# A change to a kernel

A Trainium2 kernel in raw Bass. Each change is traced through the code before it is run; then its result is given, and at the end why.

## The inputs

From the reference program:

~~~python
kernel_name = 'mk_macaron_d4_jaxref_r8_cdd0c4'
~~~

The reference program's inputs, by name, type and shape:

~~~text
L0_attn_x: float32 [16, 256, 128]
L0_attn_wq: float32 [128, 128]
L0_attn_bq: float32 [128]
L0_attn_wk: float32 [128, 128]
L0_attn_bk: float32 [128]
L0_attn_wv: float32 [128, 128]
L0_attn_bv: float32 [128]
L0_attn_wo: float32 [128, 128]
L0_attn_bo: float32 [128]
L0_ffn_router_w: float32 [128, 8]
L0_ffn_router_b: float32 [8]
L0_ffn_w1: float32 [8, 128, 1024]
L0_ffn_b1: float32 [8, 1024]
L0_ffn_w2: float32 [8, 512, 128]
L0_ffn_b2: float32 [8, 128]
L1_attn_Wq: float32 [128, 128]
L1_attn_Wk: float32 [128, 128]
L1_attn_Wv: float32 [128, 128]
L1_attn_Wo: float32 [128, 128]
L1_attn_bo: float32 [128]
L1_ffn_router_w: float32 [64, 128]
L1_ffn_w_gate: float32 [64, 128, 96]
L1_ffn_w_up: float32 [64, 128, 96]
L1_ffn_w_down: float32 [64, 96, 128]
L1_ffn_ws_gate_up: float32 [128, 192]
L1_ffn_ws_down: float32 [96, 128]
L2_attn_W_Q: float32 [128, 1024]
L2_attn_W_K: float32 [128, 1024]
L2_attn_W_V: float32 [128, 1024]
L2_attn_W_fc: float32 [1024, 128]
L2_attn_gamma: float32 [128]
L2_attn_beta: float32 [128]
L2_ffn_Wr: float32 [48, 128]
L2_ffn_W1: float32 [48, 4, 128, 128]
L2_ffn_b1: float32 [48, 4, 128]
L2_ffn_W2: float32 [48, 4, 128, 32]
L2_ffn_b2: float32 [48, 4, 32]
L3_attn_W_q: float32 [128, 128]
L3_attn_W_k: float32 [128, 128]
L3_attn_W_v: float32 [128, 128]
L3_attn_W_o: float32 [128, 128]
L3_ffn_w1_w: float32 [512, 128]
L3_ffn_w1_s: float32 [512]
L3_ffn_w2_w: float32 [512, 128]
L3_ffn_w2_s: float32 [512]
L3_ffn_h1_w: float32 [512, 512]
L3_ffn_h1_s: float32 [512]
L3_ffn_h2_w: float32 [512, 512]
L3_ffn_h2_s: float32 [512]
L3_ffn_w3_w: float32 [128, 512]
L3_ffn_w3_s: float32 [128]
~~~

## The kernel

This version passes the check below. Parts that the changes do not touch are left out, as marked.

~~~python
from contextlib import ExitStack, contextmanager
import concourse.bass as bass
from concourse import mybir
F32 = mybir.dt.float32
BF16 = mybir.dt.bfloat16
U32 = mybir.dt.uint32
ALU = mybir.AluOpType
ACT = mybir.ActivationFunctionType
AX = mybir.AxisListType
P = 128
D = 128
B, N = 16, 256
TOKENS = B * N
TILES = TOKENS // P
CT = 4
CW = CT * P
CHUNKS = TILES // CT
class Signal:
    def __init__(self, sem, ahead):
        self.sem = sem
        self.ahead = ahead
    def past(self, n):
        return n + 1 + self.ahead
class Stage:
# ... lines 25 to 32 left out
    def sig(self, name, ahead=0):
        s = Signal(self.ctx.enter_context(self.nc.semaphore(self.prefix + name)), ahead)
        self.made.append(s)
        return s
# ... lines 37 to 39 left out
    def reset_pool_dmas(self, pool):
        nums = [s.sem.num for s in self.pools]
        pool.dma_reset(range(min(nums), max(nums) + 1))
    def sb(self, name, shape, dt=F32):
        return self.ctx.enter_context(self.nc.sbuf_tensor(self.prefix + name, shape, dt))
    def ps(self, name, shape, dt=F32):
        return self.ctx.enter_context(self.nc.psum_tensor(self.prefix + name, shape, dt))
    def ready(self):
        nums = [s.sem.num for s in self.made]
        self.nc.sync.sem_clear(range(min(nums), max(nums) + 1))
        if self.pools:
            nums = [s.sem.num for s in self.pools]
# ... lines 52 to 62 left out
class Core:
    def __init__(self, nc, ctx, inputs, out):
# ... lines 65 to 67 left out
        def sb(name, shape, dt=F32):
            return ctx.enter_context(nc.sbuf_tensor(name, shape, dt))
# ... lines 70 to 75 left out
        self.ident = sb("ident", [P, P])
# ... lines 77 to 80 left out
        self.xnt = sb("xnt", [P, 2, CW])
        self.all_xn = sb("all_xn", [P, TILES, D])
        self.rows_dram = nc.dram_tensor("rows_dram", (TOKENS, D), F32, kind="Internal").ap()
        self.table_dram = nc.dram_tensor("table_dram", (TOKENS + 64, D + 68), F32, kind="Internal").ap()
        self.acc_dram = nc.dram_tensor("acc_dram", (4 * (TOKENS + 64), D), F32, kind="Internal").ap()
# ... lines 86 to 91 stand in the diff
    s.tp_banks = tp_banks
    s.xn_ready = s.sig("xn_ready")
    s.tp_ready = s.sig("tp_ready", 2)
    s.xnt_ready = s.sig("xnt_ready", 2)
    s.scale_ready = s.sig("scale_ready")
    s.var_ready = s.sig("var_ready")
    s.tp = s.ps("tp", [P, tp_banks, CW])
def ln_scales_dve(dve, core, s, ln_eps=1e-5):
# ... lines 100 to 115 left out
def ln_scales_pool(pool, core, s, chunks=range(CHUNKS)):
# ... lines 117 to 120 left out
def ln_dve(dve, core, s, c, u, copied=None):
# ... lines 122 to 127 left out
        last = dve.tensor_scalar(core.xn[:, u, j, :], core.x[:, bass.ds(t, 1), :],
                                 core.mean[:, bass.ds(t, 1)], core.rstd[:, bass.ds(t, 1)],
                                 ALU.subtract, ALU.mult)
    last.then_inc(s.xn_ready.sem, 1)
def ln_pe(pe, core, s, c, u):
    pe.wait_ge(s.xn_ready.sem, s.xn_ready.past(c))
    pe.wait_ge(s.xnt_ready.sem, s.xnt_ready.past(c - s.tp_banks))
    for j in range(CT):
        last = pe.transpose(s.tp[:, u % s.tp_banks, j * P:(j + 1) * P], core.xn[:, u, j, :], core.ident[:, :])
    last.then_inc(s.tp_ready.sem, 1)
def ln_act(act, core, s, c, u):
    act.wait_ge(s.tp_ready.sem, s.tp_ready.past(c))
    act.activation(core.xnt[:, u, :], s.tp[:, u % s.tp_banks, :], ACT.Copy).then_inc(s.xnt_ready.sem, 1)
def new_sums_dve(dve, core, c, tiles=range(CT)):
    for j in tiles:
        t = c * CT + j
        last = dve.bn_stats(core.sums[:, bass.ds(t, 1), :], core.x[:, bass.ds(t, 1), :])
    return last
def each_pair(eng, first, last, body):
    assert first % 2 == 0 and last % 2 == 0
    with eng.Fori(first // 2, last // 2) as pair:
# ... lines 149 to 156 left out
HEADS = 16
# ... lines 158 to 179 left out
        self.after = s.sb("after", [P, TILES], BF16)
# ... lines 181 to 183 left out
def l0_ffn(core, held, load):
# ... lines 185 to 190 left out
    with stage(nc) as s:
# ... lines 192 to 271 left out
        y_done = s.sig("y_done")
# ... lines 273 to 348 left out
        def _(dve):
# ... lines 350 to 377 left out
            for c in range(CHUNKS):
# ... lines 379 to 385 left out
                dve.tensor_tensor(rows(logits, c * CT, CT), yp[:, 0:CT * EXPERTS].rearrange("p (t e) -> p t e", e=EXPERTS),
                                  rb[:, :].unsqueeze(1).to_broadcast([P, CT, EXPERTS]), ALU.add).then_inc(logits_kept.sem, 1)
# ... lines 388 to 444 left out
            dve.tensor_tensor(slot_id[:, :, 1, :], slot_hot[:, :, :],
                              held.after[:, :].unsqueeze(2).to_broadcast([P, TILES, SLOTS]), ALU.mult).then_inc(tile_ids.sem, 1)
# ... lines 447 to 478 left out
            def add(i):
                dve.wait_ge(y_done.sem, y_done.past(i))
                xi = xg[:, bass.ds(i, 1), 0:D]
                dve.tensor_tensor(xi, yp[:, 0:P].unsqueeze(1), xi, ALU.add).then_inc(y_taken.sem, 1)
# ... lines 483 to 500 left out
        def _(act):
            for c in range(CHUNKS):
                ln_act(act, core, s, c, c % 2)
            def fill_xs(i, u, half, more):
                act.wait_ge(gathered[u].sem, half * 16 + 16 * (more + 1))
# ... lines 506 to 509 left out
            def keep_xst(i, u):
                act.wait_ge(xt_done.sem, xt_done.past(i))
                act.activation(xst[:, u, :], xt, ACT.Copy).then_inc(xst_kept.sem, 1)
# ... lines 513 to 516 left out
            act.activation(slot_id[:, :, 0, :], slot_hot[:, :, :], ACT.Copy, scale=held.part[:, 0:1]).then_inc(part_ids.sem, 1)
# ... lines 518 to 523 left out
            def body(i, u, before, after, half):
# ... lines 525 to 531 left out
                act.activation(ht[:, u, :, :], htp[:, u, :, :], ACT.Copy, scale=0.5).then_inc(ht_kept.sem, 1)
# ... lines 533 to 542 left out
        def _(pe):
# ... lines 544 to 546 left out
            for c in range(CHUNKS):
                if c + 1 < CHUNKS:
                    ln_pe(pe, core, s, c + 1, 1 - c % 2)
                pe.wait_ge(s.xnt_ready.sem, s.xnt_ready.past(c))
# ... lines 551 to 574 left out
            def turn(i, u):
                pe.wait_ge(xs_ready.sem, xs_ready.past(i))
                pe.wait_ge(xst_kept.sem, xst_kept.past(i - 1))
                pe.transpose(xt, xs[:, u, 0:D], core.ident[:, :]).then_inc(xt_done.sem, 1)
# ... lines 579 to 610 left out
def l0_attn(core):
    nc, w = core.nc, core.w
    NT = N // P
# ... lines 614 to 617 left out
    with stage(nc) as s:
# ... lines 619 to 637 left out
        ot = s.sb("ot", [P, NT, P])
# ... lines 639 to 646 left out
        filled = s.sig("filled")
# ... lines 648 to 651 left out
        xnt_ready = s.sig("xnt_ready")
# ... lines 653 to 659 left out
        o_ready = s.sig("o_ready")
        o_turned = s.sig("o_turned")
        ot_kept = s.sig("ot_kept")
        y_done = s.sig("y_done")
        x_added = s.sig("x_added")
# ... lines 665 to 755 left out
            def add(b):
                xs = rows(core.x, b * NT, NT)
                dve.wait_ge(y_done.sem, y_done.past(b))
                dve.tensor_tensor(xs, xs, back[:, 1, :, :], ALU.add).then_inc(x_added.sem, 1)
                dve.drain()
                for t in range(NT):
                    dve.bn_stats(core.sums[:, bass.ds(b * NT + t, 1), :], core.x[:, bass.ds(b * NT + t, 1), :])
# ... lines 763 to 823 left out
        def _(pe):
# ... lines 825 to 851 left out
            def out_product(b):
                pe.wait_ge(ot_kept.sem, ot_kept.past(b))
                for t in range(NT):
                    pe.matmul(back[:, 1, t, :], ot[:, t, :], wo[:, :], start=True, stop=False)
                    last = pe.matmul(back[:, 1, t, :], ones_b[:, :], bias3[:, 3 * P:4 * P], start=False, stop=True)
                last.then_inc(y_done.sem, 1)
# ... lines 858 to 884 left out
def l1_ffn(core):
    nc, w = core.nc, core.w
    EXPERTS, _, F = w["L1_ffn_w_gate"].shape
    CAP = 64
    PAIRS = EXPERTS // 2
    TOP = 8
    RING = 4
    HALF = TILES // 2
    ROUNDS = CAP // TOP
    GROUP = 4
# ... lines 895 to 899 left out
    with stage(nc) as s:
# ... lines 901 to 955 left out
        tp = s.ps("tp", [P, 2, CW])
# ... lines 957 to 969 left out
        xnt_ready = s.sig("xnt_ready")
# ... lines 971 to 998 left out
        y_done = s.sig("y_done")
# ... lines 1000 to 1097 left out
        def _(dve):
# ... lines 1099 to 1195 left out
            pairs = lambda t: t[:, :].rearrange("p (n u) -> p u n", u=2)
# ... lines 1197 to 1237 left out
        def _(act):
# ... lines 1239 to 1250 left out
            def exp(c):
                act.wait_ge(shifted.sem, shifted.past(c))
                here = table_rows[:, c * CT:(c + 1) * CT, D:D + EXPERTS]
# ... lines 1254 to 1388 left out
def l1_attn(core):
# ... lines 1390 to 1392 left out
    with stage(nc) as s:
# ... lines 1394 to 1398 left out
        kn = s.sb("kn", [P, CT, P])
        qt = s.sb("qt", [P, CT, P])
# ... lines 1401 to 1421 left out
        y_done = s.sig("y_done")
        x_added = s.sig("x_added", 1)
# ... lines 1424 to 1434 left out
        def _(dve):
# ... lines 1436 to 1443 left out
            def invert(c, u):
                dve.wait_ge(exp_done.sem, exp_done.past(2 * c + 1))
                dve.reciprocal(ksum[:, u, :], ksum[:, u, :])
                dve.reciprocal(qsum[:, u, :], qsum[:, u, :])
                dve.drain()
                dve.tensor_scalar(ksum[:, u, :], ksum[:, u, :], CTX_SCALE, None, ALU.mult)
# ... lines 1450 to 1512 left out
        def _(pe):
# ... lines 1514 to 1533 left out
            def body(c, u, ahead=2):
# ... lines 1535 to 1562 left out
                last.then_inc(y_done.sem, 1)
# ... lines 1564 to 1568 left out
def l2_ffn(core, held=None):
# ... lines 1570 to 1572 left out
    CAP = int(1.5 * TOKENS / EXPERTS)
# ... lines 1574 to 1576 left out
    LANES = 32
# ... lines 1578 to 1585 left out
    with stage(nc) as s:
# ... lines 1587 to 1608 left out
        before = s.sb("before", [P, CAP // 2])
# ... lines 1610 to 1636 left out
        tp = s.ps("tp", [P, 2, CW])
# ... lines 1638 to 1644 left out
        filled = s.sig("filled")
# ... lines 1646 to 1651 left out
        xnt_ready = s.sig("xnt_ready")
# ... lines 1653 to 1671 left out
        y_done = s.sig("y_done")
# ... lines 1673 to 1684 left out
        def _(sp):
# ... lines 1686 to 1692 left out
            sp.wait_ge(filled.sem, 1)
# ... lines 1694 to 1711 left out
            def move(g):
                sp.wait_ge(best_found.sem, best_found.past(g))
                sp.dma_start(other[0:LANES, :, :], lists[LANES:2 * LANES, :, :]).then_inc(moved.sem, 16)
                sp.dma_start(other[2 * LANES:3 * LANES, :, :], lists[3 * LANES:P, :, :]).then_inc(moved.sem, 16)
            def move2(g):
                sp.wait_ge(sorted_ready.sem, sorted_ready.past(g))
                sp.dma_start(other2[:, :, :], merge[2 * LANES:3 * LANES, 1, :, :]).then_inc(moved2.sem, 16)
            move(0)
            move2(0)
            for n in range(EXPERTS - RING):
                sp.wait_ge(y_done.sem, y_done.past(n))
# ... lines 1723 to 1734 left out
        def _(pool):
            ln_scales_pool(pool, core, s, range(2))
            pool.memset(zero[:, :, :], 0.0).then_inc(filled.sem, 1)
# ... lines 1738 to 1744 left out
            def gather(n):
                if n in (0, LANES):
                    pool.wait_ge(index_ready.sem, index_ready.past(n // LANES))
# ... lines 1748 to 1768 left out
        def _(dve):
# ... lines 1770 to 1815 left out
            def sort_step(j):
                n = 3 * LANES
                far = CAP // 2 >> j
                def half(buf, field, side):
# ... lines 1820 to 1861 left out
            def place(g):
                dve.wait_ge(slots_turned.sem, slots_turned.past(g))
                first, count = GROUPS[g]
                here = slice(first, first + count)
# ... lines 1866 to 1902 left out
            for q in range(4):
                dve.wait_ge(acc_loaded[q].sem, 32)
                c8 = slice(q * 8, (q + 1) * 8)
# ... lines 1906 to 1910 left out
        def _(act):
            act.wait_ge(wr_turned.sem, 1)
            act.activation(wr[:, 0:EXPERTS], lp[:, 0, 0:EXPERTS], ACT.Copy)
            act.activation(wr[:, EXPERTS:2 * LANES], lp[:, 0, 0:2 * LANES - EXPERTS], ACT.Copy)
            act.activation(b1[:, :, :], lp[:, 1, 0:S * EXPERTS].rearrange("p (j e) -> p j e", e=EXPERTS), ACT.Copy).then_inc(wr_kept.sem, 1)
            def keep_logits(i):
                act.wait_ge(routed.sem, routed.past((i // 2 + 1) * CHUNKS - 2 + i % 2))
                act.activation(lt[:, i // 2, i % 2, :], lp[:, i, :], ACT.Copy).then_inc(logits_kept.sem, 1)
            for c in range(CHUNKS):
                act.wait_ge(tp_ready.sem, tp_ready.past(c))
                act.activation(xnt[:, c, :], tp[:, c % 2, :], ACT.Copy).then_inc(xnt_ready.sem, 1)
            for i in range(4):
                keep_logits(i)
            if held:
                for (m, ob, _, _), loaded in zip(held.mats, raw_loaded):
                    act.wait_ge(loaded.sem, 32)
                    for o in range(ob):
                        last = act.activation(raw[m][:, o, :], raw[m][:, o, :], ACT.Copy, scale=scl[m][:, o:o + 1])
                    last.then_inc(raw_scaled.sem, 1)
                n = 0
                for m, ob, width, half in held.mats:
                    for o in range(ob if width > P else 1):
                        act.wait_ge(raw_turned.sem, raw_turned.past(n))
                        to = held.wt[m][:, 0, :].rearrange("p (q i) -> p q i", q=4) if width == P else held.wt[m][:, :, o * P:(o + 1) * P]
                        act.activation(to, hu[:, n % 2, :].rearrange("p (q i) -> p q i", q=4), ACT.Copy, scale=half).then_inc(wt_kept.sem, 1)
# ... lines 1936 to 1939 left out
            def turn(n):
# ... lines 1941 to 1943 left out
                act.activation(xgt[:, n % 2, :], tp[:, 0, 0:P], ACT.Copy).then_inc(xt_kept.sem, 1)
            def gelu(n):
                u = n % 2
                act.wait_ge(h_done.sem, h_done.past(n))
                if n >= 2:
                    act.wait_ge(y_done.sem, y_done.past(n - 2))
# ... lines 1950 to 1952 left out
            def keep(n):
                u = n % 2
                if n in (0, LANES):
                    act.wait_ge(index_ready.sem, index_ready.past(n // LANES))
                act.wait_ge(y_done.sem, y_done.past(n))
                if n >= RING:
                    act.wait_ge(added[u].sem, 16 * ((n - RING) // 2 + 1))
                act.activation(yo[:, n % RING, :].rearrange("p (j c) -> p j c", j=S),
                               lp[:, u, :].rearrange("p (j c) -> p j c", j=S)[:, :, 0:K], ACT.Copy,
# ... lines 1962 to 1974 left out
        def _(pe):
            pe.wait_ge(w_loaded.sem, 32)
            pe.transpose(lp[:, 0, 0:EXPERTS], wr_raw[:, :], core.ident[0:EXPERTS, 0:EXPERTS])
            for j in range(S):
                last = pe.transpose(lp[:, 1, j * EXPERTS:(j + 1) * EXPERTS], b1_raw[:, j * P:(j + 1) * P], core.ident[0:EXPERTS, 0:EXPERTS])
            last.then_inc(wr_turned.sem, 1)
            def turn_x(c):
                pe.wait_ge(xn_ready.sem, xn_ready.past(c))
                if c >= 2:
                    pe.wait_ge(xnt_ready.sem, xnt_ready.past(c - 2))
                for j in range(CT):
                    last = pe.transpose(tp[:, c % 2, j * P:(j + 1) * P], core.all_xn[:, c * CT + j, :], core.ident[:, :])
                last.then_inc(tp_ready.sem, 1)
            def route(g, c):
                lanes = slice(c // 2 * LANES, (c // 2 + 1) * LANES)
                pe.matmul(lp[lanes, 2 * g + c % 2, :], wr[:, g * LANES:(g + 1) * LANES], xnt[:, c, :],
# ... lines 1991 to 1993 left out
            for c in range(CHUNKS):
                if c + 1 < CHUNKS:
                    turn_x(c + 1)
                pe.wait_ge(xnt_ready.sem, xnt_ready.past(c))
# ... lines 1998 to 2000 left out
            def turn_slots(g):
                pe.wait_ge(listed.sem, listed.past(g))
                for a in range(2):
                    last = pe.transpose(slots(g)[:, a, :], final[:, a, :], core.ident[0:LANES, 0:LANES])
                last.then_inc(slots_turned.sem, 1)
            if held:
                n = 0
                for k, (m, ob, width, _) in enumerate(held.mats):
                    pe.wait_ge(raw_scaled.sem, raw_scaled.past(k))
                    for o in range(ob if width > P else 1):
                        pe.wait_ge(wt_kept.sem, wt_kept.past(n - 2))
                        for q in range(4):
                            block_of = raw[m][:, q, :] if width == P else raw[m][:, o, q * P:(q + 1) * P]
                            last = pe.transpose(hu[:, n % 2, q * P:(q + 1) * P], block_of, core.ident[:, :])
# ... lines 2015 to 2022 left out
            def turn(n):
# ... lines 2024 to 2026 left out
                pe.transpose(tp[:, 0, 0:P], xg[:, n % RING, :], core.ident[:, :]).then_inc(xt_done.sem, 1)
# ... lines 2028 to 2036 left out
            def down(n):
# ... lines 2038 to 2044 left out
                pe.matmul(lp[:, u, :].rearrange("p (j c) -> p j c", j=S)[:, :, 0:K], ones_b[:, :],
                          b2[:, n, :].rearrange("p (j c) -> p j c", j=S), start=False, stop=True).then_inc(y_done.sem, 1)
# ... lines 2047 to 2057 left out
def l2_attn(core):
    nc, w = core.nc, core.w
    HV = 64
    PAIRS = w["L2_attn_W_Q"].shape[1] // P
    HALVES = PAIRS * P // CW
    PH = CW // P
# ... lines 2064 to 2069 stand in the diff
        wk = s.sb("wk", [P, PAIRS * P])
        wv = s.sb("wv", [P, PAIRS * P])
        wfc = s.sb("wfc", [P, PAIRS, P])
        gamma = s.sb("gamma", [P, P])
        beta = s.sb("beta", [P, P])
# ... lines 2075 to 2083 stand in the diff
        rm = s.sb("rm", [P, NT, 2])
        rv = s.sb("rv", [P, NT])
        rd = s.sb("rd", [P, NT])
        power = s.sb("power", [P, NT])
        pj = s.ps("pj", [P, 2, CW])
        kn = s.ps("kn", [P, 4, CW])
        y = s.ps("y", [P, 2, NT, P])
        w_loaded = s.sig("w_loaded")
        vectors_loaded = s.sig("vectors_loaded")
        filled = s.sig("filled")
        projected = s.sig("projected")
# ... lines 2095 to 2105 stand in the diff
        rd_ready = s.sig("rd_ready")
        s.ready()
        block = s.ctx.enter_context(nc.Block())
        @block.sync
        def _(sp):
            for t, m in ((wq, "W_Q"), (wk, "W_K"), (wv, "W_V")):
                sp.dma_start(t[:, :], w[f"L2_attn_{m}"]).then_inc(w_loaded.sem, 16)
# ... lines 2113 to 2122 stand in the diff
                pool.wait_ge(rv_ready.sem, rv_ready.past(b))
# ... lines 2124 to 2141 stand in the diff
                    dve.tensor_scalar(r[:, i, t, :], core.x[:, bass.ds(j, 1), :], core.mean[:, bass.ds(j, 1)],
                                      core.rstd[:, bass.ds(j, 1)], ALU.subtract, ALU.mult)
                dve.drain()
                dve.wait_ge(y_done.sem, y_done.past(n))
                dve.tensor_tensor(r[:, i, :, :], r[:, i, :, :], y[:, i, :, :], ALU.add).then_inc(x_added.sem, 1)
                dve.drain()
                for t in range(NT):
                    dve.bn_stats(rs[:, t, :], r[:, i, t, :])
                dve.drain()
                for t in range(NT):
                    dve.bn_aggr(rm[:, t, :], rs[:, t, :])
                dve.drain()
                dve.tensor_scalar(rv[:, :], rm[:, :, 1], 1e-5, None, ALU.add).then_inc(rv_ready.sem, 1)
                dve.wait_ge(rd_ready.sem, rd_ready.past(n))
                for t in range(NT):
                    dve.tensor_scalar(r[:, i, t, :], r[:, i, t, :], rm[:, t, 0:1], rd[:, t:t + 1], ALU.subtract, ALU.mult)
                dve.drain()
                for v, op in ((gamma, ALU.mult), (beta, ALU.add)):
                    dve.tensor_tensor(r[:, i, :, :], r[:, i, :, :], v[:, :].unsqueeze(1).to_broadcast([P, NT, P]), op)
                    dve.drain()
                xs = rows(core.x, n * NT, NT)
                dve.tensor_tensor(xs, xs, r[:, i, :, :], ALU.add)
                dve.drain()
                for t in range(NT):
                    dve.bn_stats(core.sums[:, bass.ds(n * NT + t, 1), :], core.x[:, bass.ds(n * NT + t, 1), :])
# ... lines 2167 to 2218 stand in the diff
                if 0 in pairs:
                    pe.wait_ge(s.xnt_ready.sem, s.xnt_ready.past(c))
                for p in pairs:
                    if p == 1:
                        pe.wait_ge(v_kept.sem, v_kept.past(8 * c - 1))
                    else:
# ... lines 2225 to 2247 stand in the diff
                            pe.wait_ge(v_kept.sem, v_kept.past(8 * c + 4 * i + n - 1))
# ... lines 2249 to 2255 stand in the diff
                        for a in range(2):
                            h = 2 * p + a
# ... lines 2258 to 2286 stand in the diff
            pe.wait_ge(filled.sem, filled.past(0))
# ... lines 2288 to 2319 stand in the diff
        self.HB = self.HID // P
        HB, HID = self.HB, self.HID
        self.mats = [("w1", HB, P, 1.0), ("w2", HB, P, 1.0), ("h1", HB, HID, 1.0), ("h2", HB, HID, 1.0),
                     ("w3", 1, HID, 0.5)]
# ... lines 2324 to 2328 left out
def l3_ffn(core, held, first):
# ... lines 2330 to 2332 left out
    HALF = HB // 2
    LAYERS = ("h1", "h2")
    READS = 7
    with stage(nc) as s:
# ... lines 2337 to 2365 left out
        y_done = s.sig("y_done")
        x_added = s.sig("x_added", 2)
# ... lines 2368 to 2370 left out
        def bank(n):
# ... lines 2372 to 2377 left out
        def _(dve):
# ... lines 2379 to 2390 left out
            def layer(c, k, src):
                b11, b12, b21, b22 = (quad(src, i, n) for i in range(2) for n in range(2))
# ... lines 2393 to 2408 left out
                dve.tensor_tensor(c11[:, :, :], p1[:, :, :], bank(1), ALU.add).then_inc(taken.sem, 1)
                dve.wait_ge(product_done.sem, product_done.past(at + 2))
                dve.tensor_tensor(u2[:, :, :], p1[:, :, :], bank(4), ALU.add).then_inc(taken.sem, 1)
                dve.drain()
                dve.wait_ge(product_done.sem, product_done.past(at + 3))
                dve.tensor_tensor(u3[:, :, :], u2[:, :, :], bank(2), ALU.add).then_inc(taken.sem, 1)
                dve.drain()
                dve.wait_ge(product_done.sem, product_done.past(at + 4))
                dve.tensor_tensor(c22[:, :, :], u3[:, :, :], bank(3), ALU.add).then_inc(taken.sem, 1)
                dve.tensor_tensor(u4[:, :, :], u2[:, :, :], bank(3), ALU.add).then_inc(taken.sem, 1)
                dve.wait_ge(product_done.sem, product_done.past(at + 5))
                dve.tensor_tensor(c21[:, :, :], u3[:, :, :], bank(0), ALU.add).then_inc(taken.sem, 1)
                dve.drain()
                dve.wait_ge(product_done.sem, product_done.past(at + 6))
                dve.tensor_tensor(c12[:, :, :], u4[:, :, :], bank(1), ALU.add).then_inc(taken.sem, 1)
            def body(c, u, more=True):
# ... lines 2425 to 2433 left out
                dve.wait_ge(y_done.sem, y_done.past(c))
                xs = rows(core.x, c * CT, CT)
                dve.tensor_tensor(xs, xs, y[:, u, :, :], ALU.add).then_inc(x_added.sem, 1)
                dve.wait_ge(x_added.sem, x_added.past(c))
# ... lines 2438 to 2442 left out
        def _(act):
            ln_act(act, core, s, 0, 0)
            def body(c, u, more=True):
# ... lines 2446 to 2448 left out
                if more:
                    ln_act(act, core, s, c + 1, 1 - u)
                for k, h in ((0, hb), (1, hc)):
                    act.wait_ge(product_done.sem, product_done.past(14 * c + 7 * k))
                    act.activation(p1[:, :, :], bank(0), ACT.Copy).then_inc(p1_kept.sem, 1)
# ... lines 2454 to 2460 left out
        def _(pe):
            ln_pe(pe, core, s, 0, 0)
            def product(weights, src, n):
                for o in range(HALF):
                    for f in range(HALF):
                        last = pe.matmul(bank(n)[:, o, :], weights[:, f, o * P:(o + 1) * P], src[:, f, :],
                                         start=f == 0, stop=f == HALF - 1)
                last.then_inc(product_done.sem, 1)
            def layer(c, k, src):
                m = LAYERS[k]
                b11, b12, b21, b22 = (quad(src, i, n) for i in range(2) for n in range(2))
                s1, s2, s3, s4 = (mix[m][:, n, :, :] for n in range(4))
                before, now, gelu, ready = 2 * READS * c + READS * (k - 1), 2 * READS * c + READS * k, 8 * c, 8 * c + 4 * k
# ... lines 2474 to 2476 left out
                else:
                    pe.wait_ge(gelu_done.sem, gelu_done.past(gelu))
                    pe.wait_ge(taken.sem, taken.past(before + 5))
# ... lines 2480 to 2482 left out
                else:
                    pe.wait_ge(gelu_done.sem, gelu_done.past(gelu + 2))
                    pe.wait_ge(taken.sem, taken.past(before + 6))
# ... lines 2486 to 2499 left out
            def body(c, u, more=True):
                pe.wait_ge(s.xnt_ready.sem, s.xnt_ready.past(c))
# ... lines 2502 to 2514 left out
                pe.wait_ge(x_added.sem, x_added.past(c - 2))
# ... lines 2516 to 2523 left out
                last.then_inc(y_done.sem, 1)
# ... lines 2525 to 2527 left out
def l3_attn(core):
    nc, w = core.nc, core.w
    NT = N // P
# ... lines 2531 to 2538 left out
    HALF = HEADS // 2
# ... lines 2540 to 2543 left out
    with stage(nc) as s:
# ... lines 2545 to 2563 left out
        den = s.sb("den", [P, NT, HEADS])
        o = s.sb("o", [P, NT, P])
        ot = s.sb("ot", [P, NT, P])
# ... lines 2567 to 2598 left out
        o_turned = s.sig("o_turned", 2)
        o_ready = s.sig("o_ready")
        o_turned2 = s.sig("o_turned2")
        ot_kept = s.sig("ot_kept")
        y_done = s.sig("y_done")
        x_added = s.sig("x_added", 2)
# ... lines 2605 to 2610 left out
        def _(sp):
# ... lines 2612 to 2623 left out
            def load(c, u, i, free=True):
# ... lines 2625 to 2629 left out
                sp.dma_start(kx[0:ROWS, slot, :, :].rearrange("r h t -> r (h t)"),
                             k_dram[slot].rearrange("a d h t -> (a d) (h t)").unsqueeze(1).to_broadcast([TERMS * DH, TERMS, HEADS * N])).then_inc(kq_loaded[slot].sem, 16)
# ... lines 2632 to 2640 left out
            sp.dma_start(kx[ROWS:ALL_ROWS, :, :, :].rearrange("p u h t -> p (u h t)").rearrange("p (n t) -> p n t", t=CW),
                         ones[:, :].unsqueeze(1).to_broadcast([TERMS, SLOTS * HEADS * N // CW, CW])).then_inc(ones_loaded.sem, 16)
# ... lines 2643 to 2682 left out
        def _(dve):
# ... lines 2684 to 2698 left out
            def largest(b, i, n):
                t, pairs = n // HALF, n % HALF
                dve.wait_ge(sa_done.sem, sa_done.past(STEPS * b + n))
                dve.tensor_reduce(mx[:, i, t, 2 * pairs:2 * pairs + 2], sa[:, n % 2, :, :], AX.X, ALU.max).then_inc(max_done.sem, 1)
# ... lines 2703 to 2712 left out
            def normalise(b, t):
                dve.wait_ge(o_turned.sem, o_turned.past(NT * b + t))
                dve.reciprocal(den[:, t, :], mt[:, :, DH])
                dve.drain()
                dve.tensor_tensor(o[:, t, :].rearrange("p (h e) -> p h e", h=HEADS), mt[:, :, 0:DH],
                                  den[:, t, :].unsqueeze(2).to_broadcast([P, HEADS, DH]), ALU.mult).then_inc(o_ready.sem, 1)
            def add(b):
                xs = rows(core.x, b * NT, NT)
                dve.wait_ge(y_done.sem, y_done.past(b))
                dve.tensor_tensor(xs, xs, mb[:, 1, :].rearrange("p (t e) -> p t e", t=NT), ALU.add).then_inc(x_added.sem, 1)
                dve.drain()
                for t in range(NT):
                    dve.bn_stats(core.sums[:, bass.ds(b * NT + t, 1), :], core.x[:, bass.ds(b * NT + t, 1), :])
            dve.memset(ones[:, :], 1.0).then_inc(ones_ready.sem, 1)
            dve.memset(m3[:, :, :, TERMS:, :], 0.0)
            dve.tensor_copy(ident_b[:, :], core.ident[:, :]).then_inc(ident_ready.sem, 1)
# ... lines 2729 to 2742 left out
            def body(c, u, before, after):
                for i in range(2):
                    b = 2 * c + i
                    prev, more = i or before, i == 0 or after
# ... lines 2747 to 2766 left out
        def _(act):
            def keep(c, n):
                act.wait_ge(projected.sem, projected.past(2 * c + n))
                act.wait_ge(split_done.sem, split_done.past(2 * c + n - 2))
                act.activation(proj[:, n, :], pj[:, :], ACT.Copy, scale=1.0 / DH ** 0.5 if n else 1.0).then_inc(pj_kept.sem, 1)
# ... lines 2772 to 2775 left out
            def keep_nm(b, i):
                act.wait_ge(nm_turned.sem, nm_turned.past(b))
                act.activation(nm[:, i, :], nm_ps[:, :], ACT.Copy).then_inc(nm_kept.sem, 1)
            def keep_ob(b, half):
                act.wait_ge(av_done.sem, av_done.past(BURSTS * b + (half + 1) * (BURSTS // 2) - 1))
                act.wait_ge(o_turned.sem, o_turned.past(NT * b - 1))
                act.activation(oc[:, half, :], ob[:, half, :], ACT.Copy).then_inc(ob_kept.sem, 1)
            def keep_ot(b):
                act.wait_ge(o_turned2.sem, o_turned2.past(b))
                act.activation(ot[:, :, :], mb[:, 0, :].rearrange("p (t e) -> p t e", t=NT), ACT.Copy).then_inc(ot_kept.sem, 1)
# ... lines 2786 to 2797 left out
            def body(c, u, before, after):
                for i in range(2):
                    b = 2 * c + i
                    prev, more = i or before, i == 0 or after
# ... lines 2802 to 2822 left out
        def _(pe):
# ... lines 2824 to 2831 left out
            def row_scores(b, slot, n):
                t, pairs = n // HALF, n % HALF
# ... lines 2834 to 2852 left out
            def values(b, u, i, m):
                quad, k = m // 2, m % 2
                half, cols = quad // 2, slice(quad % 2 * N, (quad % 2 + 1) * N)
# ... lines 2856 to 2876 left out
            def out_product(b):
                pe.wait_ge(ot_kept.sem, ot_kept.past(b))
                for t in range(NT):
                    last = pe.matmul(mb[:, 1, t * P:(t + 1) * P], ot[:, t, :], wt["W_o"][:, :], start=True, stop=True)
                last.then_inc(y_done.sem, 1)
# ... lines 2882 to 2909 left out
            def body(c, u, before, after):
                for i in range(2):
                    b = 2 * c + i
                    slot, other = 2 * u + i, 2 * (1 - u) + i
                    prev, more = i or before, i == 0 or after
# ... lines 2915 to 2968 left out
            last_b = 2 * CHUNKS - 1
# ... lines 2970 to 3015 left out
        core = Core(nc, ctx, inputs, out)
# ... lines 3017 to 3047 left out
~~~

## The check

Each version is built for the chip and then run in the instruction-level simulator with its race detector on. The run must end, and the outputs must be finite and agree with the reference within bounds. A version can fail by a data race, a semaphore race, a deadlock, NaN or inf, wrong values, a read of memory that it has not written, or a refusal by the build. The simulator fills memory that was never written with NaN and refuses most reads of bytes that still belong to an earlier tile. The race detector takes semaphore waits and drains, with what follows from them, as order. Queue order serves between TensorE's matmuls and transposes, except in the row-tile case below; on another engine it does not order a compute instruction's write after an earlier compute instruction's read, whatever the distance. It also counts as data races, when nothing orders them, two engines on one PSUM bank and 32-partition quadrant, reads included; two matmuls from different row tiles of one tiling mode into one bank and quadrant; and two Pool instructions in which different Q7 cores both read or both write the same 16 partitions, the cores being counted from each operand's start partition. A wait on an engine's compute instruction covers its earlier compute instructions. Most reads of SBUF or PSUM bytes last written under another tensor's name are refused, padding included.

## Change 1, to the kernel above

~~~diff
--- before.py
+++ after.py
@@ -86,6 +86,7 @@
         self.k_dram = nc.dram_tensor("k_dram", (4, 3, D // 16, 16, N), BF16, kind="Internal").ap()
         self.q_dram = nc.dram_tensor("q_dram", (4, D // 16, 3, 16, N), BF16, kind="Internal").ap()
         self.parts_dram = nc.dram_tensor("parts_dram", (2, 2, 3, D, CW), BF16, kind="Internal").ap()
+        self.share_dram = nc.dram_tensor("share_dram", (8, CW), F32, kind="Internal").ap()
         self.x_dram = nc.dram_tensor("x_dram", (TOKENS + 1, D + 8), F32, kind="Internal").ap()
         self.y_dram = nc.dram_tensor("y_dram", (TOKENS + 1 + (TILES + 7) * P, D + 8), F32, kind="Internal").ap()
 def ln_signals(s, tp_banks=2):
@@ -2064,6 +2065,8 @@
     NT = N // P
     GROUP = PAIRS // 2
     HW1 = HV + 1
+    LANES = 32
+    COLS = P // LANES
     with stage(nc) as s:
         ln_signals(s, 1)
         wq = s.sb("wq", [P, PAIRS * P])
@@ -2075,9 +2078,11 @@
         qt = s.sb("qt", [P, 2, PAIRS, CW])
         ks = s.sb("ks", [P, NT, PAIRS * P])
         vs = s.sb("vs", [P, NT, 2 * PAIRS, HW1])
-        kvs = s.sb("kvs", [P, PAIRS, HW1])
-        den = s.sb("den", [P, 2, 2, GROUP])
-        o = s.sb("o", [P, NT, PAIRS, P])
+        kvs = s.sb("kvs", [P, PAIRS, P])
+        kss = s.sb("kss", [P, PAIRS, LANES])
+        den = s.sb("den", [P, CW])
+        share = s.sb("share", [P, PAIRS, N])
+        num = s.sb("num", [P, PAIRS, N])
         ot = s.sb("ot", [P, PAIRS, N])
         r = s.sb("r", [P, 2, NT, P])
         rs = s.sb("rs", [P, NT, 6])
@@ -2095,11 +2100,16 @@
         act_kept = s.sig("act_kept", 1)
         v_kept = s.sig("v_kept", 1)
         kv_done = s.sig("kv_done")
-        kvs_ready = s.sig("kvs_ready", 2)
-        nd_done = s.sig("nd_done")
-        o_turned = s.sig("o_turned")
-        ot_kept = s.sig("ot_kept", 1)
-        o_ready = s.sig("o_ready", 2)
+        kvs_ready = s.sig("kvs_ready")
+        kss_ready = s.sig("kss_ready")
+        den_done = s.sig("den_done")
+        den_kept = s.sig("den_kept", 1)
+        den_inverted = s.sig("den_inverted")
+        share_stored = s.sig("share_stored")
+        share_loaded = s.sig("share_loaded")
+        num_done = s.sig("num_done")
+        num_kept = s.sig("num_kept", 4)
+        ot_ready = s.sig("ot_ready")
         y_done = s.sig("y_done")
         x_added = s.sig("x_added", 1)
         rv_ready = s.sig("rv_ready")
@@ -2113,10 +2123,19 @@
             sp.dma_start(wfc[:, :, :], w["L2_attn_W_fc"].rearrange("(a p) n -> p a n", p=P)).then_inc(w_loaded.sem, 16)
             for t, m in ((gamma, "gamma"), (beta, "beta")):
                 sp.dma_start(t[:, :], w[f"L2_attn_{m}"].partition_broadcast(P)).then_inc(vectors_loaded.sem, 16)
+            with sp.Fori(0, B) as b:
+                sp.wait_ge(den_inverted.sem, den_inverted.past(b))
+                sp.dma_start(core.share_dram, den[:, :].rearrange("(r s) n -> r s n", s=LANES // 2)[:, 0, :]).then_inc(share_stored.sem, 16)
+                sp.wait_ge(share_stored.sem, b * 16 + 16)
+                for a in range(2):
+                    sp.dma_start(share[a * HV:(a + 1) * HV, :, :].rearrange("p (j q) n -> p j (q n)", j=COLS),
+                                 core.share_dram.rearrange("(j a) m -> a j m", a=2)[a].unsqueeze(0).to_broadcast([HV, COLS, CW])).then_inc(share_loaded.sem, 16)
         @block.gpsimd
         def _(pool):
             ln_scales_pool(pool, core, s)
             pool.memset(vs[:, :, :, HV:HW1], 1.0).then_inc(filled.sem, 1)
+            pool.memset(kss[:, :, :], 0.0).then_inc(filled.sem, 1)
+            pool.memset(kvs[:, :, :], 0.0).then_inc(filled.sem, 1)
             pool.memset(power[:, :], -0.5)
             pool.drain()
             with pool.Fori(0, B) as b:
@@ -2124,18 +2143,25 @@
                 pool.tensor_tensor(rd[:, :], rv[:, :], power[:, :], ALU.pow).then_inc(rd_ready.sem, 1)
         @block.vector
         def _(dve):
-            def divide(c, i, m):
-                g, t = m // NT, m % NT
-                bank = 2 - m % 2 * 2
-                dve.wait_ge(nd_done.sem, nd_done.past(4 * (2 * c + i) + m))
-                src = kn[:, bank:bank + 2, 0:GROUP * HW1].rearrange("p a (n v) -> p a n v", v=HW1)
-                dve.tensor_scalar(den[:, m % 2, :, :], src[:, :, :, HV], 1e-8, None, ALU.add)
-                dve.drain()
-                dve.reciprocal(den[:, m % 2, :, :], den[:, m % 2, :, :])
-                dve.drain()
-                dve.tensor_tensor(o[:, t, g * GROUP:(g + 1) * GROUP, :].rearrange("p n (a v) -> p a n v", a=2),
-                                  src[:, :, :, 0:HV],
-                                  den[:, m % 2, :, :].unsqueeze(3).to_broadcast([P, 2, GROUP, HV]), ALU.mult).then_inc(o_ready.sem, 1)
+            def sum_keys(b):
+                for g in range(2):
+                    dve.wait_ge(kv_done.sem, kv_done.past(2 * b + g))
+                    for a in range(2):
+                        rows_a = slice(a * HV, (a + 1) * HV)
+                        last = dve.tensor_copy(kss[rows_a, g * GROUP:(g + 1) * GROUP, a * LANES // 2],
+                                               kn[rows_a, g, 0:GROUP * HW1].rearrange("p (n v) -> p n v", v=HW1)[:, :, HV])
+                last.then_inc(kss_ready.sem, 1)
+            def invert(b):
+                dve.wait_ge(den_done.sem, den_done.past(b))
+                dve.tensor_scalar(den[:, :], s.tp[:, 0, :], 1e-8, None, ALU.add).then_inc(den_kept.sem, 1)
+                dve.drain()
+                dve.reciprocal(den[:, :], den[:, :]).then_inc(den_inverted.sem, 1)
+            def divide(b):
+                dve.wait_ge(share_loaded.sem, b * 32 + 32)
+                for h in range(2):
+                    here = slice(h * GROUP, (h + 1) * GROUP)
+                    dve.wait_ge(num_kept.sem, num_kept.past(4 * b + 2 * h + 1))
+                    dve.tensor_tensor(ot[:, here, :], num[:, here, :], share[:, here, :], ALU.mult).then_inc(ot_ready.sem, 1)
             def add(n, i):
                 for t in range(NT):
                     j = n * NT + t
@@ -2167,52 +2193,61 @@
             ln_scales_dve(dve, core, s)
             ln_dve(dve, core, s, 0, 0)
             dve.wait_ge(vectors_loaded.sem, 32)
+            dve.wait_ge(filled.sem, filled.past(2))
             def body(c, u, before, after):
                 for i in range(2):
-                    for m in range(4):
-                        divide(c, i, m)
+                    b = 2 * c + i
+                    sum_keys(b)
+                    invert(b)
                     if i == 0 and after:
                         ln_dve(dve, core, s, c + 1, 1 - u)
                     if i or before:
-                        add(2 * c + i - 1, 1 - i)
+                        add(b - 1, 1 - i)
+                    divide(b)
             each_chunk(dve, body)
             add(2 * CHUNKS - 1, 1)
         @block.scalar
         def _(act):
-            def keep_q(c, u):
-                for p in range(PAIRS):
+            def keep_q(c, u, pairs=range(PAIRS)):
+                for p in pairs:
                     act.wait_ge(projected.sem, projected.past(24 * c + p))
                     act.activation(qt[:, u, p, :], pj[:, p % 2, :], ACT.Sigmoid).then_inc(act_kept.sem, 1)
             def keep_kv(c, i, g):
                 act.wait_ge(kv_done.sem, kv_done.past(4 * c + 2 * i + g))
-                act.activation(kvs[:, g * GROUP:(g + 1) * GROUP, :],
-                               kn[:, g, 0:GROUP * HW1].rearrange("p (n v) -> p n v", v=HW1), ACT.Copy).then_inc(kvs_ready.sem, 1)
+                for a in range(2):
+                    rows_a = slice(a * HV, (a + 1) * HV)
+                    last = act.activation(kvs[rows_a, g * GROUP:(g + 1) * GROUP, rows_a],
+                                          kn[rows_a, g, 0:GROUP * HW1].rearrange("p (n v) -> p n v", v=HW1)[:, :, 0:HV], ACT.Copy)
+                last.then_inc(kvs_ready.sem, 1)
+            def keep_num(b, half):
+                for k in range(2):
+                    m = 2 * half + k
+                    act.wait_ge(num_done.sem, num_done.past(4 * b + m))
+                    act.activation(num[:, 2 * m:2 * m + 2, :], kn[:, (2 + m) % 4, :].rearrange("p (a n) -> p a n", a=2),
+                                   ACT.Copy).then_inc(num_kept.sem, 1)
             ln_act(act, core, s, 0, 0)
             keep_q(0, 0)
+            act.wait_ge(filled.sem, filled.past(2))
             def body(c, u, before, after):
                 for i in range(2):
+                    b = 2 * c + i
                     for t in range(NT):
                         for h in range(HALVES):
                             n = t * HALVES + h
                             act.wait_ge(projected.sem, projected.past(24 * c + 8 + 8 * i + 2 * n))
                             act.activation(ks[:, t, h * CW:(h + 1) * CW], pj[:, 0, :], ACT.Sigmoid).then_inc(act_kept.sem, 1)
-                            if i or before:
-                                act.wait_ge(o_turned.sem, o_turned.past(4 * (2 * c + i - 1) + n))
-                                act.activation(ot[:, h * PH:(h + 1) * PH, t * P:(t + 1) * P],
-                                               s.tp[:, 0, :].rearrange("p (a n) -> p a n", n=P), ACT.Copy).then_inc(ot_kept.sem, 1)
                             act.wait_ge(projected.sem, projected.past(24 * c + 8 + 8 * i + 2 * n + 1))
                             act.activation(vs[:, t, 2 * h * PH:2 * (h + 1) * PH, 0:HV],
                                            pj[:, 1, :].rearrange("p (a v) -> p a v", v=HV), ACT.Copy).then_inc(v_kept.sem, 1)
                     for g in range(2):
                         keep_kv(c, i, g)
-                if after:
-                    ln_act(act, core, s, c + 1, 1 - u)
-                    keep_q(c + 1, 1 - u)
+                    if i and after:
+                        ln_act(act, core, s, c + 1, 1 - u)
+                    for half in range(2):
+                        keep_num(b, half)
+                        if i and after:
+                            keep_q(c + 1, 1 - u, range(4 * half, 4 * half + 4))
             each_chunk(act, body)
-            for n in range(4):
-                act.wait_ge(o_turned.sem, o_turned.past(4 * (2 * CHUNKS - 1) + n))
-                act.activation(ot[:, n % HALVES * PH:(n % HALVES + 1) * PH, n // HALVES * P:(n // HALVES + 1) * P],
-                               s.tp[:, 0, :].rearrange("p (a n) -> p a n", n=P), ACT.Copy).then_inc(ot_kept.sem, 1)
         @block.tensor
         def _(pe):
             def q_groups(c, u, pairs=range(PAIRS)):
@@ -2225,23 +2260,13 @@
                         pe.wait_ge(act_kept.sem, act_kept.past(16 * c + max(p - 2, -1)))
                     pe.matmul(pj[:, p % 2, :], wq[:, p * P:(p + 1) * P], core.xnt[:, u, :],
                               start=True, stop=True).then_inc(projected.sem, 1)
-            def turn_quad(b, n):
-                t, h = n // HALVES, n % HALVES
-                if n == 0:
-                    pe.wait_ge(o_ready.sem, o_ready.past(4 * b + 3))
-                pe.wait_ge(ot_kept.sem, ot_kept.past(4 * b + n - 1))
-                for a in range(PH):
-                    last = pe.transpose(s.tp[:, 0, a * P:(a + 1) * P], o[:, t, h * PH + a, :], core.ident[:, :])
-                last.then_inc(o_turned.sem, 1)
-            def kv_groups(c, u, i, prev):
+            def kv_groups(c, u, i):
                 for t in range(NT):
                     x_tile = core.xnt[:, u, (i * NT + t) * P:(i * NT + t + 1) * P]
                     for h in range(HALVES):
                         n = t * HALVES + h
                         pe.wait_ge(act_kept.sem, act_kept.past(16 * c + 8 + 4 * i + n - 1 - (i == 0 and n == 0)))
                         pe.matmul(pj[:, 0, :], x_tile, wk[:, h * CW:(h + 1) * CW], start=True, stop=True).then_inc(projected.sem, 1)
-                        if prev:
-                            turn_quad(2 * c + i - 1, n)
                         if i == 0 and n == 0:
                             pe.wait_ge(act_kept.sem, act_kept.past(16 * c + 7))
                         else:
@@ -2249,7 +2274,7 @@
                         pe.matmul(pj[:, 1, :], x_tile, wv[:, h * CW:(h + 1) * CW], start=True, stop=True).then_inc(projected.sem, 1)
             def kv_products(c, i, g):
                 if g == 0:
-                    pe.wait_ge(o_ready.sem, o_ready.past(4 * (2 * c + i) - 1))
+                    pe.wait_ge(num_kept.sem, num_kept.past(4 * (2 * c + i) - 1))
                 for n in range(GROUP):
                     p = g * GROUP + n
                     for t in range(NT):
@@ -2258,29 +2283,38 @@
                             last = pe.matmul(kn[a * HV:(a + 1) * HV, g, n * HW1:(n + 1) * HW1],
                                              ks[:, t, h * HV:(h + 1) * HV], vs[:, t, h, :], start=t == 0, stop=t == NT - 1)
                 last.then_inc(kv_done.sem, 1)
-            def q_products(c, u, i, m):
-                g, t = m // NT, m % NT
-                bank = 2 - m % 2 * 2
+            def denominators(c, u, i, ln):
                 b = 2 * c + i
-                pe.wait_ge(kvs_ready.sem, kvs_ready.past(2 * b + (0 if m == 0 else 1)))
-                if m != 1:
-                    pe.wait_ge(o_ready.sem, o_ready.past(4 * b + m - 2))
-                for n in range(GROUP):
-                    p = g * GROUP + n
+                pe.wait_ge(kss_ready.sem, kss_ready.past(b))
+                if ln:
+                    pe.wait_ge(s.xnt_ready.sem, s.xnt_ready.past(c + 1))
+                pe.wait_ge(den_kept.sem, den_kept.past(b - 1))
+                for q in range(2):
+                    for j in range(COLS):
+                        last = pe.matmul(s.tp[j * LANES:(j + 1) * LANES, 0, q * N:(q + 1) * N], kss[:, 2 * j + q, :],
+                                         qt[:, u, 2 * j + q, i * N:(i + 1) * N], start=True, stop=True)
+                last.then_inc(den_done.sem, 1)
+            def numerators(c, u, i, half):
+                b = 2 * c + i
+                pe.wait_ge(kvs_ready.sem, kvs_ready.past(2 * b + half))
+                if half == 0:
+                    pe.wait_ge(num_kept.sem, num_kept.past(4 * b - 3))
+                for k in range(2):
+                    m = 2 * half + k
                     for a in range(2):
-                        rows_a = slice(a * HV, (a + 1) * HV)
-                        last = pe.matmul(kn[:, bank + a, n * HW1:(n + 1) * HW1], qt[rows_a, u, p, i * N + t * P:i * N + (t + 1) * P],
-                                         kvs[rows_a, p, :], start=True, stop=True)
-                last.then_inc(nd_done.sem, 1)
-            def out_product(b, i, t, pairs=range(PAIRS)):
-                if t == 0:
-                    pe.wait_ge(ot_kept.sem, ot_kept.past(4 * b + 3))
-                    pe.wait_ge(x_added.sem, x_added.past(b - 1))
-                for p in pairs:
-                    last = pe.matmul(y[:, i, t, :], ot[:, p, t * P:(t + 1) * P], wfc[:, p, :],
-                                     start=p == 0, stop=p == PAIRS - 1)
-                if t == NT - 1 and PAIRS - 1 in pairs:
-                    last.then_inc(y_done.sem, 1)
+                        p = 2 * m + a
+                        last = pe.matmul(kn[:, (2 + m) % 4, a * N:(a + 1) * N], kvs[:, p, :], qt[:, u, p, i * N:(i + 1) * N],
+                                         start=True, stop=True)
+                    last.then_inc(num_done.sem, 1)
+            def out_product(b, i):
+                pe.wait_ge(x_added.sem, x_added.past(b - 1))
+                for t in range(NT):
+                    for p in range(PAIRS):
+                        if t == 0 and p % GROUP == 0:
+                            pe.wait_ge(ot_ready.sem, ot_ready.past(2 * b + p // GROUP))
+                        last = pe.matmul(y[:, i, t, :], ot[:, p, t * P:(t + 1) * P], wfc[:, p, :],
+                                         start=p == 0, stop=p == PAIRS - 1)
+                last.then_inc(y_done.sem, 1)
             ln_pe(pe, core, s, 0, 0)
             pe.wait_ge(w_loaded.sem, 64)
             q_groups(0, 0)
@@ -2288,32 +2322,23 @@
             def body(c, u, before, after):
                 for i in range(2):
                     b = 2 * c + i
-                    prev = i or before
-                    kv_groups(c, u, i, prev)
-                    if prev:
-                        out_product(b - 1, 1 - i, 0)
+                    kv_groups(c, u, i)
                     pe.wait_ge(act_kept.sem, act_kept.past(16 * c + 11 + 4 * i))
                     pe.wait_ge(v_kept.sem, v_kept.past(8 * c + 3 + 4 * i))
                     for g in range(2):
                         kv_products(c, i, g)
                     if i and after:
+                        pe.wait_ge(den_kept.sem, den_kept.past(b - 1))
                         ln_pe(pe, core, s, c + 1, 1 - u)
-                    for m in range(2):
-                        q_products(c, u, i, m)
-                    if prev:
-                        out_product(b - 1, 1 - i, 1)
-                    if i and after:
-                        q_groups(c + 1, 1 - u, range(0, 4))
-                    for m in range(2, 4):
-                        q_products(c, u, i, m)
-                    if i and after:
-                        q_groups(c + 1, 1 - u, range(4, 8))
+                    if i or before:
+                        out_product(b - 1, 1 - i)
+                    denominators(c, u, i, i and after)
+                    for half in range(2):
+                        numerators(c, u, i, half)
+                        if i and after:
+                            q_groups(c + 1, 1 - u, range(4 * half, 4 * half + 4))
             each_chunk(pe, body)
-            last_b = 2 * CHUNKS - 1
-            for n in range(4):
-                turn_quad(last_b, n)
-            for t in range(NT):
-                out_product(last_b, 1, t)
+            out_product(2 * CHUNKS - 1, 1)
 class L3Weights:
     def __init__(self, s):
         self.HID = 512
~~~

### Trace

1. The hunks, in order.
 - Core: adds `share_dram` (8, 512) F32.
 - Constants: LANES=32, COLS=4.
 - Buffers: `kvs` becomes [P,8,128]; new `kss` [P,8,32], `den` [P,512], `share` and `num` [P,8,256]; `o` goes.
 - Signals: `nd_done`, `o_turned`, `ot_kept`, `o_ready` go; `kvs_ready` loses its ahead; `kss_ready`, `den_*`, `share_*`, `num_*`, `ot_ready` are new.
 - SP: a loop of 16 trips stores 8 rows of `den` and loads `share` in two halves.
 - Pool: zero fills of `kss` and `kvs`, so `filled` reaches 3.
 - DVE: the old `divide` is replaced by `sum_keys` (reads kn banks 0, 1), `invert` (reads tp) and a new `divide` (SBUF only).
 - ACT: `keep_kv` writes diagonal blocks, `keep_num` reads the kn banks, the `ot` copies go.
 - PE: `turn_quad` and `q_products` go; `denominators` (tp) and `numerators` (kn banks 2,3,0,1) are new; `out_product` is reworked.

2. Layout of the denominators. `kss[rows_a, p, a * LANES // 2]` fills column 0 from rows 0-63 and column 16 from rows 64-127; the rest is zero. With K=128 and M=32, `s.tp[j*32:(j+1)*32, 0, q*N:(q+1)*N]` holds head a of pair 2j+q on row 32j+16a. Other rows are 0, then 1e-8, then 1e8 after the reciprocal: finite. The store takes rows 0,16,...,112, that is r=2j+a, with the partition step in dim 0. The load puts `share_dram[2j+a, q*256+n]` in `share[64a.., 2j+q, n]`. This matches `num`, whose row 64a+v of pair p comes from the diagonal block of `kvs`. The product is old numerator over (den + 1e-8), already in the orientation of `ot`. The values close.

3. Fills. `kvs` and `kss` are zeroed by Pool under those names. ACT and DVE both wait `filled.past(2)` = 3 before their first partial writes, and PE reads only after `kss_ready` and `kvs_ready`. This closes.

4. The tp bank. `denominators` waits `den_kept.past(b - 1)`, so the DVE read of b-1 is over; for i=1 with `after` set it also waits `xnt_ready.past(c + 1)`, so the ACT read of the LN transposes is over. `ln_pe` at i=1 is preceded by `den_kept.past(b - 1)`. At b=0, `den_kept` needs 1 and ahead is 1. The four outputs are four column tiles with one row tile, in different quadrants, and each matmul stands alone with start=True. The bank is handed over in order.

5. kn banks as written by PE. `kv_products(b)` waits `num_kept.past(4b-1)`, which is 4b+4: all four copies of b-1. `numerators` half 0 writes banks 2 and 3 after `num_kept.past(4b-3)`, value 4b+2, which covers copies m=0,1 of b-1; at b=0 it needs 2 of 4. Half 1 writes banks 0 and 1 after `kvs_ready.past(2b+1)` and, earlier in the same stream, `kss_ready.past(b)`. PE writes therefore follow both readers.

6. The two readers against each other: can DVE and ACT be in one kn bank together? `sum_keys` for b=0, g=0 has `dve.wait_ge(kv_done.sem, kv_done.past(2 * b + g))`, value 1, then reads `kn[rows_a, g, ...]` for rows 0-63 and 64-127 of bank 0. `keep_kv(0, 0, 0)` has `act.wait_ge(kv_done.sem, kv_done.past(4 * c + 2 * i + g))`, value 1, then reads `kn[rows_a, g, ...]`, the same bank 0 and the same four quadrants. Both are released by the same increment. The columns differ (column 64 of each 65 against 0 to 63), but the Trainium skill on PSUM states that ScalarE-read with VectorE-read on one bank and quadrant collides even on disjoint columns, and that hardware does not arbitrate.

7. Is there some other edge? The ACT waits near this are `filled`, `projected` and `kv_done`; none is set by DVE after `sum_keys`. DVE reaches `sum_keys` after `vectors_loaded`, `filled` and the LN work; it waits on no ACT signal after `keep_kv`. `kss_ready` and `kvs_ready` are both waited only by PE, which joins them afterwards. For a middle trip, b=7: c=3, i=1, g=0 gives past(14) = 15 on both sides, again one increment. The last, b=15, g=1 gives past(31) = 32 on both. `kv_done` orders each read after the PE write, not one read against the other. The suspicion does not close: it is an unordered pair on one bank and quadrant in every trip. In the old code bank g of the key-value products was read by ACT alone at this point, DVE coming in only after `nd_done`, so this pairing is new.

8. SP loop and WAR cases. `den` is rewritten by `invert(b)` after DVE waited `share_loaded` at 32b in `divide(b-1)`; SP issued those loads only after `share_stored` reached 16b. `share` and `share_dram` are rewritten after `den_inverted.past(b)`, behind `divide(b-1)` on DVE. Two loads share `share_loaded`, but the wait is for the full 32 and the next pair cannot start before it. `num` is rewritten by `keep_num(b)` after `num_done`, behind `kss_ready(b)`, behind `divide(b-1)`. `ot` is rewritten by `divide(b)` after `add(b-1)` waited `y_done(b-1)`. These close.

9. Deadlock. In trip i=1 with after set: `ln_dve(c+1)` ran in i=0, PE does `ln_pe`, ACT does `ln_act` after `keep_kv`, PE then passes `xnt_ready` for `denominators`. `out_product(b-1)` needs `ot_ready` from `divide(b-1)`, which precedes `sum_keys(b)`. `invert(b)` needs `denominators(b)`, which precedes `add(b-1)`'s signals and does not wait on it; `x_added.past(b - 2)` is older. Progress holds. After the loop one `out_product` and one `add` match.

10. Build. Net SBUF growth is about 13 KiB per partition; the total cannot be formed from the printed lines. Operands start at partitions 0, 32, 64 or 96; the DVE product has both inputs at partition 0. No refusal is visible.

11. Weighing. Values, hand-overs and progress look sound. The unordered DVE and ACT reads of kn bank g, both released by one `kv_done` increment, are met at b=0, and the check counts two engines on one bank and quadrant, reads included. The forecast is a data race by PSUM bank conflict between `sum_keys` and `keep_kv`.

Verdict before the run: it fails with a data race (chance of passing: 4 in 100).

### Result

The version was refused by the build.

~~~text
AssertionError: Cannot rearrange SBTensorHandle or PSumTensorHandle across different partitions
  line 3070, in kernel: build(nc, aps, out)
  line 3049, in build: run(core)
  line 2119, in l2_attn: @block.sync
  line 2128, in _: sp.dma_start(core.share_dram, den[:, :].rearrange("(r s) n -> r s n", s=LANES // 2)[:, 0, :]).then_inc(share_stored.sem, 16)
~~~

## Trying a fix

The build stops at line 2128, the store into `core.share_dram`. `den[:, :].rearrange("(r s) n -> r s n", s=LANES // 2)` splits the partition dimension of an SBUF tensor, 128 = 8 x 16, before `[:, 0, :]` picks rows 0, 16, ..., 112; the message refuses that split. Change 1 added this line. The other printed rearrangements in l2_attn split only free or DRAM dimensions. A repair must choose those rows without regrouping partitions. DRAM may be regrouped, so `share_dram` can hold all 128 rows, and the load can take row 32j + 16a as "(j a s) m" with s = 0. The store stays one DMA with its counts unchanged. The refusal also hid the fault found in steps 6 and 7 of the trace; here `sum_keys` is made to follow `keep_kv`, so it waits on `kvs_ready`.

~~~diff
--- before.py
+++ after.py
@@ -87,5 +87,5 @@
         self.q_dram = nc.dram_tensor("q_dram", (4, D // 16, 3, 16, N), BF16, kind="Internal").ap()
         self.parts_dram = nc.dram_tensor("parts_dram", (2, 2, 3, D, CW), BF16, kind="Internal").ap()
-        self.share_dram = nc.dram_tensor("share_dram", (8, CW), F32, kind="Internal").ap()
+        self.share_dram = nc.dram_tensor("share_dram", (P, CW), F32, kind="Internal").ap()
         self.x_dram = nc.dram_tensor("x_dram", (TOKENS + 1, D + 8), F32, kind="Internal").ap()
         self.y_dram = nc.dram_tensor("y_dram", (TOKENS + 1 + (TILES + 7) * P, D + 8), F32, kind="Internal").ap()
@@ -2126,9 +2126,9 @@
             with sp.Fori(0, B) as b:
                 sp.wait_ge(den_inverted.sem, den_inverted.past(b))
-                sp.dma_start(core.share_dram, den[:, :].rearrange("(r s) n -> r s n", s=LANES // 2)[:, 0, :]).then_inc(share_stored.sem, 16)
+                sp.dma_start(core.share_dram, den[:, :]).then_inc(share_stored.sem, 16)
                 sp.wait_ge(share_stored.sem, b * 16 + 16)
                 for a in range(2):
                     sp.dma_start(share[a * HV:(a + 1) * HV, :, :].rearrange("p (j q) n -> p j (q n)", j=COLS),
-                                 core.share_dram.rearrange("(j a) m -> a j m", a=2)[a].unsqueeze(0).to_broadcast([HV, COLS, CW])).then_inc(share_loaded.sem, 16)
+                                 core.share_dram.rearrange("(j a s) m -> a s j m", a=2, s=LANES // 2)[a, 0, :, :].unsqueeze(0).to_broadcast([HV, COLS, CW])).then_inc(share_loaded.sem, 16)
         @block.gpsimd
         def _(pool):
@@ -2146,5 +2146,5 @@
             def sum_keys(b):
                 for g in range(2):
-                    dve.wait_ge(kv_done.sem, kv_done.past(2 * b + g))
+                    dve.wait_ge(kvs_ready.sem, kvs_ready.past(2 * b + g))
                     for a in range(2):
                         rows_a = slice(a * HV, (a + 1) * HV)
~~~

The store has no partition split, and all of `den` is written, so its 128 rows are finite. The load still brings the row that was r = 2j + a, now row 32j + 16a, to `share`. `kvs_ready.past(2 * b + g)` follows the ACT reads of kn bank g and, through them, `kv_done`; ACT never waits for `sum_keys` before that increment, so no cycle arises. The next ACT reads of banks 0 and 1 lie behind `kss_ready`. The risks left are the SBUF total, which rests on lines left out, and the form of the broadcast load. A pass is likely. Chance of passing: 80 in 100.

The patched version passed the check.

The run confirms that the three hunks, four changed lines, together build and pass in the simulator; the version was not run on a chip. None was tested alone, so the race cure is not separately proven. The patch cures both faults and keeps the change. It gives up the eight-row store, as all 128 rows now go to DRAM, and the overlap of `sum_keys` with `keep_kv` on one bank. "ACT never waits for `sum_keys`" holds only within a trip: through `num_done`, ACT waits behind the previous trip's `sum_keys`.

## Why change 1 failed

The deciding rule is the builder's, stated by its message, and it is applied at the split itself, so a later index such as `[:, 0, :]` cannot help. The neighbouring load builds because `"p (j q) n -> p j (q n)"` leaves `p` whole. Before the change, the SP body had no store from `den`.

The second fault rests on the rule of the check that two engines on one PSUM bank and quadrant need an order, reads included. No run showed it, because the build stopped first.

On a chip. The build refuses this version, so no program exists and nothing reaches a chip.

The trace in hindsight. Step 2 went wrong. It replaced the written expression by its result, "rows 0,16,...,112", "with the partition step in dim 0", and assumed that the builder would form that view. Step 10 then tested start partitions and SBUF growth and closed with "No refusal is visible", never returning to the rearrange. The printed line was enough: `den` comes from `s.sb("den", [P, CW])`, and `(r s)` is its first axis.

The pair named in steps 6 and 7 is a fault by the stated rule of the check and by the Trainium skill's PSUM page. The patched version orders it, so its pass does not show what the pair alone would have done. A build refusal still comes before any race, and step 11 did not weigh one.

To carry over. When a change adds a rearrange on an SBUF or PSUM tensor, check whether it splits or merges the partition axis before working out which rows it selects. When the rows go through DRAM anyway, the whole tensor can be stored and the split made on the DRAM side.
